# A change to a kernel

A Trainium2 kernel in raw Bass. Each change is traced through the code before it is run; then its result is given, and at the end why.

## The inputs

The reference program's inputs, by name, type and shape:

~~~text
x: float32 [50000, 256]
src: int32 [75000]
dst: int32 [75000]
L0_gnn_W0: float32 [256, 256]
L0_gnn_b0: float32 [256]
L0_gnn_W1: float32 [256, 256]
L0_gnn_b1: float32 [256]
L0_gnn_W2: float32 [256, 256]
L0_gnn_b2: float32 [256]
L0_ffn_W_fx: float32 [256, 512]
L0_ffn_b_fx: float32 [512]
L0_ffn_W_x: float32 [256, 512]
L0_ffn_b_x: float32 [512]
L0_ffn_W_slice: float32 [64, 64]
L0_ffn_b_slice: float32 [64]
L0_ffn_W_q: float32 [64, 64]
L0_ffn_W_k: float32 [64, 64]
L0_ffn_W_v: float32 [64, 64]
L0_ffn_W_out: float32 [512, 256]
L0_ffn_b_out: float32 [256]
L0_ffn_temperature: float32 [1, 8, 1, 1]
~~~

## The kernel

This version passes the check below. Parts that the changes do not touch are left out, as marked.

~~~python
import concourse.bass as bass
from concourse import mybir
from contextlib import ExitStack
P = 128
FP32 = mybir.dt.float32
FP16 = mybir.dt.float16
I32 = mybir.dt.int32
ALU = mybir.AluOpType
ACT = mybir.ActivationFunctionType
AX = mybir.AxisListType
BANK = 512
PAD = 1 << 16
EPS = 1e-5
class Turn:
    def __init__(self, g, at, unroll, end):
        self.g, self.at, self.unroll, self.end = g, at, unroll, end
        self.n = at if g is None else g * unroll + at
    def plus(self, d):
        return Turn(self.g, self.at + d, self.unroll, self.end)
    def slot(self, buffers):
        return self.at % buffers
    def uses(self, buffers):
        before = self.at // buffers
        return before if self.g is None else self.g * (self.unroll // buffers) + before
    def reused(self, buffers):
        return self.at >= buffers
    def exists(self):
        return self.g is not None or 0 <= self.at < self.end
# ... lines 29 to 31 left out
def steps(eng, lo, hi, unroll, end=None, behind=0, ahead=0):
    end = hi if end is None else end
    first = min(max(lo, BUFFERS + behind), hi)
    rounds = max(min(hi, end - 1 - ahead) - first, 0) // unroll
    rounds = rounds if rounds > 1 else 0
    for n in range(lo, first):
        yield Turn(None, n, unroll, end)
    if rounds:
        with eng.Fori(0, rounds) as g:
            for u in range(unroll):
                yield Turn(g, first + u, unroll, end)
    for n in range(first + rounds * unroll, hi):
        yield Turn(None, n, unroll, end)
def at(t, d, op):
    if t.plus(d).exists():
        op(t.plus(d))
class Chain:
    def __init__(self, eng, sem):
        self.eng, self.sem, self.base, self.count = eng, sem, 0, 0
    def at(self, base):
        self.base, self.count = base, 0
    def link(self, ins):
        self.mark(ins)
        self.wait()
# ... lines 56 to 58 left out
    def wait(self):
        self.eng.wait_ge(self.sem, self.base + self.count)
class Phase(ExitStack):
    count = 0
    def __init__(self, nc):
# ... lines 64 to 67 left out
        self.passed = nc.alloc_semaphore(f"passed_{self.number}")
        self.semaphores.append(self.passed)
# ... lines 70 to 75 left out
def wait_apart(eng, sem, value, passed):
    eng.wait_ge(sem, value)
    eng.sem_inc(passed, 1)
def spread(ap, shape_ap):
    return bass.AP(ap.tensor, ap.offset, [[0, P]] + list(shape_ap))
def gnn_ffn(nc, x, src, dst, gw, gb, W_fx, b_fx, W_x, b_x, W_slice, b_slice, W_q, W_k, W_v,
            W_out, b_out, temperature, out):
    Phase.count = 0
    N, D = x.shape
    E = src.shape[0]
    NT = -(-N // P)
    NP = NT * P
# ... lines 88 to 93 left out
    KE = -(-E // P)
# ... lines 95 to 97 left out
    SCALE = float(C) ** -0.5
    assert D == 256 and C == 64 and INNER == 512 and NT <= 391 + 120 and NT > 12
    tables = [nc.dram_tensor(f"features_{l}", (NP, D), FP32).ap() for l in range(LAYERS)]
    node_sums = nc.dram_tensor("node_sums", (NP + P, D), FP32).ap()
    x2_dram = nc.dram_tensor("x2_rows", (NP, D), FP32).ap()
    w_dram = nc.dram_tensor("slice_weights", (NP, INNER), FP32).ap()
    dinv_dram = nc.dram_tensor("dinv_rows", (NP, 1), FP32).ap()
    def rows(ap, t, count=P):
        return ap[bass.ds(t.n * P, count), :]
    ctx = ExitStack()
    with ctx:
        def sb(name, shape, dt=FP32, c=ctx):
            name = f"{name}_{c.number}" if c is not ctx else name
            return c.enter_context(nc.sbuf_tensor(name, shape, dt))
# ... lines 112 to 116 left out
        def sem(name, phase):
            handle = nc.alloc_semaphore(f"{name}_{phase.number}")
            phase.semaphores.append(handle)
            return handle
        ident = sb("ident", [P, P])
        W = max(NT, P)
        iota_i = sb("iota_i", [P, W], I32)
        iota = sb("iota", [P, W])
        iota_h = sb("iota_h", [P, W], FP16)
        before_h = sb("before_h", [P, P], FP16)
        not_before_h = sb("not_before_h", [P, P], FP16)
        ones_h = sb("ones_h", [P, P], FP16)
        zero_h = sb("zero_h", [P, P], FP16)
# ... lines 130 to 133 left out
        lane = sb("lane", [P, 1])
# ... lines 135 to 144 left out
        wout_sb = sb("wout_sb", [C, H, D])
        bout_sb = sb("bout_sb", [P, D])
        temp_sb = sb("temp_sb", [P, H])
        rtemp = sb("rtemp", [P, H])
        wlog = sb("wlog", [P, FC, INNER])
        blog = sb("blog", [P, INNER])
        wxT = sb("wxT", [C, FC, H, P])
        bxw = sb("bxw", [C, H, P])
        dinv = sb("dinv", [P, NT])
        cinv = sb("cinv", [P, NT])
# ... lines 155 to 160 stand in the diff
        dst_f = sb("dst_f", [P, KE])
        other = sb("other", [P, KE])
        overflow_i = sb("overflow_i", [P, 1], I32)
        token_sum = sb("token_sum", [P, IC, D])
        mix = sb("mix", [P, IC, D])
        weight_sum = sb("weight_sum", [P, INNER])
        with Phase(nc) as c:
            loaded = sem("weights_loaded", c)
            made = sem("constants_made", c)
            xT_done = sem("wx_transposed", c)
# ... lines 171 to 177 left out
            with nc.Block() as block:
# ... lines 179 to 194 left out
                def _(sp):
                    for to, frm in pairs:
                        sp.dma_start(to, frm).then_inc(loaded, 16)
# ... lines 198 to 201 left out
                def _(pool):
                    ch = Chain(pool, made)
                    ch.mark(nc.gpsimd.iota(iota_i[:], pattern=[[1, W]], base=0, channel_multiplier=0))
                    ch.mark(nc.gpsimd.iota(lane_i[:], pattern=[[0, 1]], base=0, channel_multiplier=1))
# ... lines 206 to 209 left out
                    ch.mark(nc.gpsimd.tensor_copy(iota[:], iota_i[:]))
                    ch.mark(nc.gpsimd.tensor_copy(iota_h[:], iota_i[:]))
                    ch.mark(nc.gpsimd.tensor_copy(lane[:], lane_i[:]))
                    ch.mark(nc.gpsimd.affine_select(out=ident[:], in_=ident[:], compare_op=ALU.not_equal,
                                                    fill=1.0, base=0, pattern=[[-1, P]], channel_multiplier=1))
                    ch.mark(nc.gpsimd.affine_select(out=before_h[:], in_=before_h[:], compare_op=ALU.is_gt,
                                                    fill=0.0, base=0, pattern=[[1, P]], channel_multiplier=-1))
# ... lines 217 to 219 left out
                    ch.mark(nc.gpsimd.affine_select(out=earlier[:], in_=earlier[:], compare_op=ALU.is_gt,
                                                    fill=0.0, base=0, pattern=[[-1, P]], channel_multiplier=1))
# ... lines 222 to 246 left out
                def _(dve):
# ... lines 248 to 265 left out
                    for f in range(FC):
                        dve.wait_ge(log_done, H + (f + 1) * H)
                        ch.link(nc.vector.tensor_tensor(heads(wlog[:, f, :]), heads(psW[:]), scale, ALU.mult))
                    ch.link(nc.vector.tensor_tensor(heads(blog[:]), heads(blog[:]), scale, ALU.mult))
        with Phase(nc) as c:
            slot_keys = [sb(f"slot_keys{i}", [P, NT], c=c) for i in range(2)]
            deg = sb("deg", [P, NT], c=c)
            src_tile = sb("src_tile", [P, KE], c=c)
            src_lane = sb("src_lane", [P, KE], c=c)
            self_lane = sb("self_lane", [P, KE], c=c)
            key1 = sb("key1", [P, KE], c=c)
            key2 = sb("key2", [P, KE], c=c)
# ... lines 278 to 288 stand in the diff
            rank_key2 = sb("rank_key2", [P, 2, P], FP16, c)
            counts = sb("counts", [P, NT], c=c)
            most = sb("most", [P, 1], c=c)
            over = sb("over", [P, 1], c=c)
            dec = [sb(f"dec{i}", [P, NT], I32, c) for i in range(3)]
            valid = sb("valid", [P, NT], c=c)
            fa = sb("fa", [P, NT], c=c)
            fb = sb("fb", [P, NT], c=c)
            ps_rank = [ps(f"ps_rank{i}", [P, NT], c=c) for i in range(2)]
            ps_deg = ps("ps_deg", [P, NT], c=c)
            ps_self = ps("ps_self", [P, NT], c=c)
            ps_key = [ps(f"ps_key{i}", [P, NT], c=c) for i in range(2)]
            cleared = sem("edges_cleared", c)
            edges_in = sem("edges_in", c)
# ... lines 303 to 308 stand in the diff
            keys_made = sem("rank_keys_made", c)
            counted = sem("column_counted", c)
            swept = sem("sweep_done", c)
            v_ch = sem("vector_chain_e", c)
            with nc.Block() as block:
                @block.gpsimd
# ... lines 315 to 320 stand in the diff
                    for to, frm in ((src_i, src), (dst_i, dst)):
                        sp.dma_start(to[0:EFULL, :], frm[0:EFULL * KE].rearrange("(p k) -> p k", k=KE)).then_inc(edges_in, 16)
                        if EREST:
                            sp.dma_start(to[EFULL:EFULL + 1, 0:EREST],
                                         frm[EFULL * KE:E].rearrange("(a k) -> a k", a=1)).then_inc(edges_in, 16)
                    sp.wait_ge(edges_in, 64 if EREST else 32)
# ... lines 327 to 336 stand in the diff
                @block.tensor
                def _(pe):
                    pe.wait_ge(split, 1)
                    for bank in (*ps_rank, ps_deg, ps_self, *ps_key):
                        nc.tensor.matmul(bank[:], zero_h[:], iota_h[:, :NT], start=True, stop=False,
# ... lines 342 to 364 stand in the diff
                    last.then_inc(swept, 1)
                @block.vector
                def _(dve):
                    ch = Chain(dve, v_ch)
                    dve.wait_ge(edges_in, 64 if EREST else 32)
                    V = nc.vector
                    def part(to, frm, op0, a, op1=None, b=None):
                        ch.link(V.tensor_scalar(scratch_i[:], frm[:], a, b, op0, *((op1,) if op1 else ())))
                        ch.link(V.tensor_copy(to[:], scratch_i[:]))
                    ch.link(V.tensor_copy(src_f[:], src_i[:]))
                    ch.link(V.tensor_copy(dst_f[:], dst_i[:]))
                    ch.link(V.tensor_tensor(other[:], src_f[:], dst_f[:], ALU.not_equal))
                    part(src_tile, src_i, ALU.logical_shift_right, 7)
                    part(src_lane, src_i, ALU.bitwise_and, P - 1)
                    ch.link(V.tensor_scalar(scratch_f[:], other[:], -1.0, 1.0, ALU.mult, ALU.add))
                    ch.link(V.scalar_tensor_tensor(self_lane[:], src_lane[:], 1.0, scratch_f[:], ALU.add, ALU.mult))
                    ch.link(V.tensor_scalar_add(self_lane[:], self_lane[:], -1.0))
                    part(key1, dst_i, ALU.logical_shift_right, 7)
                    part(key2, src_i, ALU.logical_shift_right, 5, ALU.bitwise_and, 3)
                    ch.link(V.scalar_tensor_tensor(key1[:], key1[:], 4.0, key2[:], ALU.mult, ALU.add))
                    ch.link(V.scalar_tensor_tensor(key1[:], key1[:], 1.0, other[:], ALU.add, ALU.mult))
                    part(key2, dst_i, ALU.bitwise_and, P - 1)
                    part(scratch_f, src_i, ALU.bitwise_and, 31)
                    ch.link(V.scalar_tensor_tensor(key2[:], key2[:], 32.0, scratch_f[:], ALU.mult, ALU.add))
                    ch.link(V.scalar_tensor_tensor(key2[:], key2[:], -2048.0, other[:], ALU.add, ALU.mult))
                    V.tensor_scalar_min(src_f[:], src_f[:], float(NP - 1)).then_inc(v_ch, 1)
                    V.tensor_scalar_min(dst_f[:], dst_f[:], float(NP - 1)).then_inc(v_ch, 1)
                    ch.count += 2
                    ch.wait()
# ... lines 394 to 421 stand in the diff
                                     (slot_keys[1], ps_key[1]), (counts, ps_rank[0])):
                        ch.mark(V.tensor_copy(to[:], bank[:]))
                    ch.wait()
                    ch.link(V.tensor_reduce(most[:], counts[:], AX.X, ALU.max))
                    ch.link(V.tensor_scalar(over[:], most[:], float(P), None, ALU.is_gt))
                    ch.link(V.tensor_copy(overflow_i[:], over[:]))
                    ch.link(V.tensor_scalar(valid[:], slot_keys[0][:], 0.0, None, ALU.is_gt))
                    ch.link(V.tensor_scalar(fa[:], slot_keys[0][:], -1.0, 0.0, ALU.add, ALU.max))
                    ch.link(V.tensor_copy(dec[0][:], fa[:]))
# ... lines 431 to 440 stand in the diff
                    ch.link(V.tensor_scalar(dec[1][:], dec[1][:], 31, None, ALU.bitwise_and))
                    ch.link(V.tensor_copy(slot_node[:], dec[0][:]))
                    ch.link(V.tensor_copy(fb[:], dec[1][:]))
                    ch.link(V.scalar_tensor_tensor(slot_node[:], slot_node[:], 32.0, fb[:], ALU.mult, ALU.add))
                    ch.link(V.scalar_tensor_tensor(slot_node[:], slot_node[:], 1.0, valid[:], ALU.add, ALU.mult))
                    ch.link(V.tensor_scalar_add(slot_node[:], slot_node[:], -1.0))
                    ch.link(V.tensor_scalar(fb[:], iota[:, :NT], float(P), lane[:], ALU.mult, ALU.add))
                    ch.link(V.tensor_tensor(fb[:], fb[:], fa[:], ALU.subtract))
                    ch.link(V.scalar_tensor_tensor(fa[:], fb[:], over[:], fa[:], ALU.mult, ALU.add))
                    ch.link(V.tensor_copy(slot_row[:], fa[:]))
                    ch.link(V.tensor_scalar(fb[:], slot_node[:], -1.0, lane[:], ALU.mult, ALU.add))
                    ch.link(V.scalar_tensor_tensor(slot_node[:], fb[:], over[:], slot_node[:], ALU.mult, ALU.add))
                    ch.link(V.tensor_scalar(fa[:], deg[:], 0.0, None, ALU.is_gt))
                    ch.link(V.tensor_scalar(fb[:], deg[:], 1.0, None, ALU.max))
                    ch.link(V.tensor_copy(deg[:], fa[:]))
                    ch.link(V.tensor_copy(dinv[:], fb[:]))
                    ch.link(V.tensor_copy(cinv[:], deg[:]))
        with Phase(nc) as c:
            dst_tile = sb("dst_tile", [P, KE], c=c)
            dst_lane = sb("dst_lane", [P, KE], c=c)
            scratch_i = sb("scratch_i2", [P, KE], I32, c)
            column = sb("column", [P, 4], I32, c)
            value = [sb(f"value{i}", [P, 1], c=c) for i in range(4)]
            hot_tile = sb("hot_tile32", [P, 2, NT], c=c)
            hot_lane = sb("hot_lane32", [P, 2, P], c=c)
            zero = sb("zero32", [P, P], c=c)
# ... lines 467 to 472 stand in the diff
            powered = sem("powered", c)
            masked = sem("masked", c)
            turned = sem("turned", c)
            copied = sem("turned_copied", c)
            written = sem("dinv_written", c)
            col_ready = sem("column_copied", c)
            got = [sem(f"value_in{i}", c) for i in range(4)]
# ... lines 480 to 485 stand in the diff
                @block.gpsimd
# ... lines 487 to 502 stand in the diff
                    def turn(frm, base):
                        for k, (lo, w) in enumerate(CH):
                            if base + k:
                                pe.wait_ge(copied, base + k)
                            nc.tensor.transpose(ps_t[0:w, :], frm[:, lo:lo + w], ident[:]).then_inc(turned, 1)
                    pe.wait_ge(masked, 1)
# ... lines 509 to 521 stand in the diff
                    ch = Chain(dve, v_ch)
                    dve.wait_ge(powered, 1)
                    V.tensor_tensor(dinv[:], raised[:], cinv[:], ALU.mult).then_inc(masked, 1)
                    for k, (lo, w) in enumerate(CH):
                        dve.wait_ge(turned, k + 1)
                        V.tensor_copy(by_tile[0:w, k, :], ps_t[0:w, :]).then_inc(copied, 1)
                    ch.link(V.memset(zero[:], 0.0))
                    ch.link(V.tensor_scalar(scratch_i[:], dst_i[:], 7, None, ALU.logical_shift_right))
                    ch.link(V.tensor_copy(dst_tile[:], scratch_i[:]))
# ... lines 531 to 548 stand in the diff
                @block.sync
                def _(sp):
                    view = dinv_dram.rearrange("(t p) a -> t (p a)", p=P)
                    for k, (lo, w) in enumerate(CH):
# ... lines 553 to 558 stand in the diff
                KE=KE, NP=NP, D=D, node_sums=node_sums, src_i=src_i, dst_i=dst_i, src_f=src_f,
                other=other, ident=ident, earlier=earlier, lane=lane,
                overflow_i=overflow_i), sb, ps, sem)
            layer(nc, l, l == LAYERS - 1, dict(
                NT=NT, D=D, FC=FC, H=H, C=C, IC=IC, INNER=INNER, LAST=LAST, N=N, table=tables[l],
                after=tables[l + 1] if l + 1 < LAYERS else None, x=x, x2_dram=x2_dram, w_dram=w_dram,
                ident=ident, iota=iota, minus_half=minus_half, eps=eps, slot_row=slot_row,
                slot_node=slot_node, selfs=selfs, dinv=dinv, cinv=cinv,
                w=gw_sb[:, l, :, :], b=gb_sb[:, l, :], wlog=wlog, blog=blog, token_sum=token_sum,
                weight_sum=weight_sum, node_sums=node_sums, overflow_i=overflow_i), sb, ps, sem)
# ... lines 569 to 571 left out
        spread_back(nc, dict(NT=NT, D=D, IC=IC, INNER=INNER, LAST=LAST, N=N, x2_dram=x2_dram, w_dram=w_dram,
                             out=out, ident=ident, mix=mix, bout_sb=bout_sb), sb, ps, sem)
def flagged(eng, overflow_i):
    return eng.value_load(overflow_i[0:1, 0:1], min_val=0, max_val=1)
def tile_rows(ap, t, count=P):
    return ap[bass.ds(t.n * P, count), :]
def layer_norm_pass(nc, x, to, NT, LAST, D, minus_half, eps, cinv, sb, sem):
    B, T = 4, 4
    NG = -(-NT // T)
    with Phase(nc) as c:
# ... lines 582 to 595 left out
        def group(ap, t):
            return ap[bass.ds(t.n * (T * P), T * P), :].rearrange("(j p) n -> p j n", p=P)
        def tiles(t):
            return T if t.g is not None or t.at < NG - 1 else NT - (NG - 1) * T
        with nc.Block() as block:
            @block.sync
            def _(sp):
                sp.wait_ge(cleared, 1)
                for t in steps(sp, 0, NG, B, ahead=0):
                    b = t.slot(B)
                    if t.reused(B):
                        sp.wait_ge(y_done, t.plus(1 - B).n)
                    if t.g is not None or t.at < NG - 1:
# ... lines 609 to 614 left out
            def _(pool):
# ... lines 616 to 618 left out
                for t in steps(pool, 0, NG, B):
# ... lines 620 to 626 left out
                    nc.gpsimd.tensor_tensor(s, s, cinv[:, bass.ds(t.n * T, k)], ALU.mult).then_inc(scale_done, 1)
            @block.vector
            def _(dve):
                def statistics(t):
                    b = t.slot(B)
                    dve.wait_ge(x_in[b], t.uses(B) * 16 + 16 * (1 if tiles(t) == T or t.g is not None else tiles(t)))
# ... lines 633 to 635 left out
                def aggregate(t):
                    b = t.slot(B)
                    wait_apart(dve, stats_done, t.n + 1, c.passed)
# ... lines 639 to 641 left out
                def normalise(t):
                    b = t.slot(B)
                    dve.wait_ge(scale_done, t.n + 1)
                    if t.reused(B):
                        dve.wait_ge(y_out[b], t.uses(B) * 16)
# ... lines 647 to 655 left out
            def _(act):
                for t in steps(act, 0, NG, B):
                    b = t.slot(B)
                    act.wait_ge(y_done, t.n + 1)
                    if t.g is not None or t.at < NG - 1:
                        act.dma_start(group(to, t), y[:, b, :, :]).then_inc(y_out[b], 16)
# ... lines 662 to 667 left out
def general_pass(nc, l, table, k, sb, ps, sem):
    KE, NP, D, node_sums = k["KE"], k["NP"], k["D"], k["node_sums"]
    src_i, dst_i, src_f, other, ident = k["src_i"], k["dst_i"], k["src_f"], k["other"], k["ident"]
    with Phase(nc) as c:
# ... lines 672 to 697 left out
        with nc.Block() as block:
            @block.sync
            def _(sp):
                with sp.If(flagged(sp, k["overflow_i"]) > 0):
                    sp.wait_ge(zeroed, 1)
                    with sp.Fori(0, NP // P + 1) as i:
                        sp.dma_start(node_sums[bass.ds(i * P, P), :], zero[:]).then_inc(clear, 16)
                    sp.wait_ge(clear, (NP // P + 1) * 16)
            @block.gpsimd
            def _(pool):
                with pool.If(flagged(pool, k["overflow_i"]) > 0):
                    pool.wait_ge(clear, (NP // P + 1) * 16)
                    with pool.Fori(0, KE) as n:
                        wait_apart(pool, row_made, n * 2 + 1, c.passed)
                        nc.gpsimd.tensor_copy(col[:, 0:1], dst_i[:, bass.ds(n, 1)]).then_inc(index, 1)
                        nc.gpsimd.tensor_copy(col[:, 1:2], row_f[:, 0:1]).then_inc(index, 1)
                        wait_apart(pool, index, n * 3 + 2, c.passed)
                        for to, frm, i, s in ((feat, table, 0, in_feat), (have, node_sums, 1, in_have)):
                            nc.gpsimd.indirect_dma_start(
                                out=to[:], out_offset=None, in_=frm[:, :],
                                in_offset=bass.IndirectOffsetOnAxis(ap=col[:, i:i + 1], axis=0)).then_inc(s, 16)
                        wait_apart(pool, row_made, n * 2 + 2, c.passed)
                        nc.gpsimd.tensor_copy(col[:, 2:3], row_f[:, 1:2]).then_inc(index, 1)
                        wait_apart(pool, index, n * 3 + 3, c.passed)
                        wait_apart(pool, sums_made, n + 1, c.passed)
                        nc.gpsimd.indirect_dma_start(
                            out=node_sums[:, :], out_offset=bass.IndirectOffsetOnAxis(ap=col[:, 2:3], axis=0),
                            in_=new[:], in_offset=None).then_inc(scattered, 16)
                        pool.wait_ge(scattered, n * 16 + 16)
            @block.vector
            def _(dve):
                V = nc.vector
                with dve.If(flagged(dve, k["overflow_i"]) > 0):
                    V.memset(zero[:], 0.0).then_inc(zeroed, 1)
                    with dve.Fori(0, KE) as n:
                        ch = Chain(dve, v_ch)
                        ch.at(n * 7)
                        V.tensor_copy(row_f[:, 0:1], src_f[:, bass.ds(n, 1)]).then_inc(row_made, 1)
# ... lines 736 to 744 left out
                        ch.link(V.tensor_scalar(row_f[:, 1:2], row_f[:, 1:2], k["lane"][:], None, ALU.add))
# ... lines 746 to 748 left out
                        V.tensor_scalar(feat[:], feat[:], other[:, bass.ds(n, 1)], None, ALU.mult).then_inc(scaled, 1)
# ... lines 750 to 761 left out
def layer(nc, l, fused, k, sb, ps, sem):
    NT, D, FC, H, C, IC, INNER, LAST = (k[n] for n in ("NT", "D", "FC", "H", "C", "IC", "INNER", "LAST"))
    ident, iota, dinv = k["ident"], k["iota"], k["dinv"]
    B = BUFFERS
    with Phase(nc) as c:
# ... lines 767 to 774 left out
        ps_sum = [ps(f"ps_sum{l}_{i}", [P, D], c=c) for i in range(2)]
# ... lines 776 to 782 left out
        sums = sem("sums_done", c)
# ... lines 784 to 824 left out
        def scale_own(eng, make, t):
            b = t.slot(B)
            eng.wait_ge(own_in[b], t.uses(B) * 16 + 16)
            if t.reused(B):
                eng.wait_ge(sums, t.plus(1 - B).n)
            make(scaled_own[:, b, :], own[:, b, :], k["selfs"][:, bass.ds(t.n, 1)]).then_inc(own_scaled, 1)
        with nc.Block() as block:
            @block.sync
            def _(sp):
                sp.wait_ge(cleared, B + 1)
                def load_own(t):
                    b = t.slot(B)
                    if t.reused(B):
                        sp.wait_ge(own_scaled, t.plus(1 - B).n)
                    sp.dma_start(own[:, b, :], tile_rows(k["table"], t)).then_inc(own_in[b], 16)
                def load_x(t):
                    b, n = t.slot(B), t.rows(LAST)
                    if t.reused(B):
                        sp.wait_ge(y_done, t.plus(1 - B).n)
# ... lines 844 to 867 left out
            def _(pool):
                over = flagged(pool, k["overflow_i"])
# ... lines 870 to 889 left out
                def program(source):
                    def gather(t):
                        b = t.slot(B)
                        if t.reused(B):
                            wait_apart(pool, sums, t.plus(1 - B).n, c.passed)
                        nc.gpsimd.tensor_copy(row[:, b:b + 1], k["slot_row"][:, bass.ds(t.n, 1)]).then_inc(row_made, 1)
                        wait_apart(pool, row_made, t.n + 1, c.passed)
                        nc.gpsimd.indirect_dma_start(
                            out=others[b][:], out_offset=None, in_=source[0:NT * P, :],
                            in_offset=bass.IndirectOffsetOnAxis(ap=row[:, b:b + 1], axis=0),
# ... lines 900 to 913 left out
            def _(pe):
                def aggregate(t):
# ... lines 916 to 918 left out
                    if t.reused(2):
                        pe.wait_ge(sums_copied, t.plus(-1).n)
                    for f in range(FC):
# ... lines 922 to 924 left out
                        if f == 0:
                            pe.wait_ge(others_in[q], t.uses(B) * 16 + 16)
                        last = nc.tensor.matmul(ps_sum[b][:, part], others[q][:, part], pick[:, q, :],
                                                start=False, stop=True)
                    last.then_inc(sums, 1)
                def project(t):
                    b = t.slot(2)
                    pe.wait_ge(sums_copied, t.n + 1)
                    if t.reused(2):
                        pe.wait_ge(z_done, t.plus(-1).n)
# ... lines 935 to 974 left out
            def _(dve):
                V = nc.vector
                def pick_others(t):
                    b = t.slot(B)
                    if t.reused(B):
                        dve.wait_ge(sums, t.plus(1 - B).n)
                    V.tensor_scalar(pick[:, b, :], iota[:, :P], k["slot_node"][:, bass.ds(t.n, 1)], None,
                                    ALU.is_equal).then_inc(picks, 1)
                def with_bias(t):
                    b = t.slot(2)
                    dve.wait_ge(outs_done, t.n + 1)
                    if t.reused(2) and not fused:
                        dve.wait_ge(y_done, t.plus(-1).n)
# ... lines 988 to 991 left out
                def statistics(t):
# ... lines 993 to 995 left out
                    dve.wait_ge(x_in[q], t.uses(B) * 16 + 16)
                    if t.reused(B):
                        dve.wait_ge(y_out[q], t.uses(B) * 16)
# ... lines 999 to 1002 left out
                    wait_apart(dve, stats_done, t.n + 1, c.passed)
                    V.bn_aggr(mv[:, b, :], stats[:, b, :]).then_inc(var_done, 1)
                def normalise(t):
                    b, q = t.slot(2), t.slot(B)
                    dve.wait_ge(rstd_done, t.n + 1)
                    if t.reused(B):
                        dve.wait_ge(tokens_done, t.plus(1 - B).n)
                    V.tensor_scalar(xn[:, q, :], y[:, q, :], mv[:, b, 0:1], rstd[:, b, :], ALU.subtract,
                                    ALU.mult).then_inc(xn_done, 1)
                def bias_and_max(t):
                    b = t.slot(2)
                    dve.wait_ge(logits_done, t.n + 1)
                    if t.reused(2):
                        dve.wait_ge(exp_done, t.plus(-1).n * H)
# ... lines 1017 to 1019 left out
                def divide(t):
# ... lines 1021 to 1024 left out
                    if t.reused(B):
                        dve.wait_ge(w_out[q], t.uses(B) * 16)
                        dve.wait_ge(wsum_done, t.plus(1 - B).n + 1)
                        dve.wait_ge(tokens_done, t.plus(1 - B).n)
                    V.tensor_tensor(heads(w[:, q, :]), heads(ex[:, b, :]),
                                    rtot[:, b, :].unsqueeze(2).to_broadcast([P, H, C]), ALU.mult).then_inc(w_done, 1)
# ... lines 1031 to 1048 left out
            def _(act):
                def copy_sums(t):
                    b = t.slot(2)
                    act.wait_ge(sums, t.n + 1)
                    if t.reused(2):
                        act.wait_ge(outs_done, t.plus(-1).n)
                    nc.scalar.activation(sumT[:, b, :], ps_sum[b], ACT.Copy).then_inc(sums_copied, 1)
                def relu(t):
                    b, q = t.slot(2), t.slot(B)
                    act.wait_ge(z_done, t.n + 1)
                    if t.reused(B):
                        act.wait_ge(y_out[q], t.uses(B) * 16)
                    nc.scalar.activation(y[:, q, :], z[:, b, :], ACT.Relu,
                                         scale=k["cinv"][:, bass.ds(t.n, 1)]).then_inc(y_done, 1)
                def copy_turned(t):
                    b = t.slot(2)
                    act.wait_ge(turned, t.n + 1)
                    if t.reused(2):
                        act.wait_ge(logits_done, t.plus(-1).n)
                    nc.scalar.activation(xnT[:, b, :], ps_T[:], ACT.Copy).then_inc(turned_copied, 1)
                def exponentials(t):
                    b = t.slot(2)
                    act.wait_ge(max_done, t.n + 1)
                    if t.reused(2):
                        act.wait_ge(w_done, t.plus(-1).n)
                    for h in range(H):
                        part = slice(h * C, (h + 1) * C)
                        nc.scalar.activation(ex[:, b, part], lg[:, b, part], ACT.Exp, bias=nmx[:, b, h:h + 1],
                                             accum_out=tot[:, b, h:h + 1]).then_inc(exp_done, 1)
# ... lines 1078 to 1090 left out
def slices(nc, k, sb, ps, sem):
    D, FC, H, C, IC, INNER = (k[n] for n in ("D", "FC", "H", "C", "IC", "INNER"))
# ... lines 1093 to 1209 left out
def spread_back(nc, k, sb, ps, sem):
    NT, D, IC, INNER, LAST = (k[n] for n in ("NT", "D", "IC", "INNER", "LAST"))
    with Phase(nc) as c:
# ... lines 1213 to 1228 left out
        with nc.Block() as block:
            @block.sync
            def _(sp):
                for t in steps(sp, 0, NT, U):
                    b = t.slot(4)
                    if t.reused(4):
                        sp.wait_ge(turned, t.plus(-3).n)
                        sp.wait_ge(biased, t.plus(-3).n)
# ... lines 1237 to 1239 left out
            def _(pe):
                def turn(t):
                    b = t.slot(2)
                    pe.wait_ge(w_in[t.slot(4)], t.uses(4) * 16 + 16)
                    if t.reused(2):
                        pe.wait_ge(copied, t.plus(-1).n)
# ... lines 1246 to 1249 left out
                def mixing(t):
                    b = t.slot(2)
                    pe.wait_ge(copied, t.n + 1)
                    if t.reused(2):
                        pe.wait_ge(o_done, t.plus(-1).n)
# ... lines 1255 to 1264 left out
            def _(act):
                def copy(t):
                    b = t.slot(2)
                    act.wait_ge(turned, t.n + 1)
                    if t.reused(2):
                        act.wait_ge(mixed, t.plus(-1).n)
# ... lines 1271 to 1283 left out
            def _(dve):
                def bias(t):
                    dve.wait_ge(x_in[t.slot(4)], t.uses(4) * 16 + 16)
                    if t.reused(2):
                        dve.wait_ge(o_done, t.plus(-1).n)
                    nc.vector.tensor_tensor(xb[:, t.slot(2), :], x2[:, t.slot(4), :], k["bout_sb"][:],
                                            ALU.add).then_inc(biased, 1)
                def add(t):
                    dve.wait_ge(mixed, t.n + 1)
                    dve.wait_ge(biased, t.n + 1)
                    if t.reused(4):
                        dve.wait_ge(o_out[t.slot(4)], t.uses(4) * 16)
                    nc.vector.tensor_tensor(o[:, t.slot(4), :], ps_o[t.slot(2)][:], xb[:, t.slot(2), :],
                                            ALU.add).then_inc(o_done, 1)
# ... lines 1298 to 1320 left out
~~~

## The check

Each version is built for the chip and then run in the instruction-level simulator with its race detector on. The run must end, and the outputs must be finite and agree with the reference within bounds. A version can fail by a data race, a semaphore race, a deadlock, NaN or inf, wrong values, a read of memory that it has not written, or a refusal by the build. The simulator fills memory that was never written with NaN and refuses most reads of bytes that still belong to an earlier tile.

## Change 1, to the kernel above

~~~diff
--- before.py
+++ after.py
@@ -155,6 +155,8 @@
         selfs = sb("selfs", [P, NT])
         slot_row = sb("slot_row", [P, NT], I32)
         slot_node = sb("slot_node", [P, NT])
+        slot_tile = sb("slot_tile", [P, NT])
+        slot_lane = sb("slot_lane", [P, NT])
         src_i = sb("src_i", [P, KE], I32)
         dst_i = sb("dst_i", [P, KE], I32)
         src_f = sb("src_f", [P, KE])
@@ -278,11 +280,12 @@
             scratch_i = sb("scratch_i", [P, KE], I32, c)
             scratch_f = sb("scratch_f", [P, KE], c=c)
             tile_hot = sb("tile_hot", [P, 4, NT], FP16, c)
-            lane_hot = sb("lane_hot", [P, 2, P], FP16, c)
-            self_hot = sb("self_hot", [P, 2, P], FP16, c)
-            before_o = sb("before_o", [P, 2, P], FP16, c)
-            not_before_o = sb("not_before_o", [P, 2, P], FP16, c)
-            all_o = sb("all_o", [P, 2, P], FP16, c)
+            lane_hot = sb("lane_hot", [P, 4, P], FP16, c)
+            self_hot = sb("self_hot", [P, 4, P], FP16, c)
+            before_o = sb("before_o", [P, 4, P], FP16, c)
+            not_before_o = sb("not_before_o", [P, 4, P], FP16, c)
+            all_o = sb("all_o", [P, 4, P], FP16, c)
+            self_col = sb("self_col", [P, 4], c=c)
             rank = sb("rank", [P, 2], c=c)
             picked = sb("picked", [P, 2, NT], c=c)
             rank_key1 = sb("rank_key1", [P, 2, P], FP16, c)
@@ -303,6 +306,8 @@
             split = sem("edges_split", c)
             tile_hot_made = sem("tile_hot_made", c)
             lane_hot_made = sem("lane_hot_made", c)
+            self_col_made = sem("self_col_made", c)
+            self_hot_made = sem("self_hot_made", c)
             masks_made = sem("rank_masks_made", c)
             ranked = sem("prefix_in_psum", c)
             rank_read = sem("rank_read", c)
@@ -315,6 +320,15 @@
                 def _(pool):
                     nc.gpsimd.memset(src_i[:], PAD).then_inc(cleared, 1)
                     nc.gpsimd.memset(dst_i[:], PAD).then_inc(cleared, 1)
+                    pool.wait_ge(split, 1)
+                    for t in steps(pool, 0, KE, 4):
+                        b = t.slot(4)
+                        if t.reused(4):
+                            wait_apart(pool, counted, t.plus(-3).n, c.passed)
+                        nc.gpsimd.tensor_copy(self_col[:, b:b + 1], self_lane[:, bass.ds(t.n, 1)]).then_inc(self_col_made, 1)
+                        wait_apart(pool, self_col_made, t.n + 1, c.passed)
+                        nc.gpsimd.tensor_scalar(self_hot[:, b, :], iota[:, :P], self_col[:, b:b + 1], None,
+                                                ALU.is_equal).then_inc(self_hot_made, 1)
                 @block.sync
                 def _(sp):
                     sp.wait_ge(cleared, 2)
@@ -327,10 +341,10 @@
                 @block.scalar
                 def _(act):
                     act.wait_ge(split, 1)
-                    for t in steps(act, 0, KE, 2):
-                        b = t.slot(2)
-                        if t.reused(2):
-                            act.wait_ge(counted, t.plus(-1).n)
+                    for t in steps(act, 0, KE, 4):
+                        b = t.slot(4)
+                        if t.reused(4):
+                            act.wait_ge(counted, t.plus(-3).n)
                         for to, frm in ((before_o, before_h), (not_before_o, not_before_h), (all_o, ones_h)):
                             nc.scalar.activation(to[:, b, :], frm[:], ACT.Copy,
                                                  scale=other[:, bass.ds(t.n, 1)]).then_inc(masks_made, 1)
@@ -342,23 +356,30 @@
                                          skip_group_check=True)
                     def add(bank, lhs, rhs):
                         return nc.tensor.matmul(bank[:], lhs, rhs, start=False, stop=False, skip_group_check=True)
-                    def finish(t):
-                        b = t.slot(2)
-                        pe.wait_ge(rank_read, t.n + 1)
-                        add(ps_rank[b], not_before_o[:, b, :], tile_hot[:, t.slot(4), :])
-                        pe.wait_ge(keys_made, (t.n + 1) * 2)
-                        add(ps_key[0], rank_key1[:, b, :], tile_hot[:, t.slot(4), :])
-                        add(ps_key[1], rank_key2[:, b, :], tile_hot[:, t.slot(4), :]).then_inc(counted, 1)
-                    for t in steps(pe, 0, KE, 4):
-                        b, hot = t.slot(2), tile_hot[:, t.slot(4), :]
+                    def count(t):
+                        q, hot = t.slot(4), tile_hot[:, t.slot(4), :]
                         pe.wait_ge(tile_hot_made, t.n + 1)
                         pe.wait_ge(masks_made, (t.n + 1) * 3)
-                        add(ps_rank[b], before_o[:, b, :], hot).then_inc(ranked, 1)
-                        add(ps_rank[1 - b], all_o[:, b, :], hot)
-                        pe.wait_ge(lane_hot_made, (t.n + 1) * 2)
-                        add(ps_deg, lane_hot[:, b, :], hot)
-                        add(ps_self, self_hot[:, b, :], hot)
-                        finish(t)
+                        add(ps_rank[t.slot(2)], before_o[:, q, :], hot).then_inc(ranked, 1)
+                        pe.wait_ge(lane_hot_made, t.n + 1)
+                        add(ps_deg, lane_hot[:, q, :], hot)
+                        pe.wait_ge(self_hot_made, t.n + 1)
+                        add(ps_self, self_hot[:, q, :], hot)
+                    def finish(t):
+                        b, q = t.slot(2), t.slot(4)
+                        pe.wait_ge(rank_read, t.n + 1)
+                        add(ps_rank[b], not_before_o[:, q, :], tile_hot[:, q, :])
+                        if t.plus(1).exists():
+                            q1 = t.plus(1).slot(4)
+                            add(ps_rank[b], all_o[:, q1, :], tile_hot[:, q1, :])
+                        pe.wait_ge(keys_made, (t.n + 1) * 2)
+                        add(ps_key[0], rank_key1[:, b, :], tile_hot[:, q, :])
+                        add(ps_key[1], rank_key2[:, b, :], tile_hot[:, q, :]).then_inc(counted, 1)
+                    for t in steps(pe, 0, KE + 1, 4, end=KE, behind=1):
+                        at(t, 0, count)
+                        if t.g is None and t.at == 0:
+                            add(ps_rank[1], all_o[:, 0, :], tile_hot[:, 0, :])
+                        at(t, -1, finish)
                     for bank in (*ps_rank, ps_deg, ps_self, *ps_key):
                         last = nc.tensor.matmul(bank[:], zero_h[:], iota_h[:, :NT], start=False, stop=True,
                                                 skip_group_check=True)
@@ -394,28 +415,31 @@
                     ch.link(V.tensor_copy(src_i[:], src_f[:]))
                     V.tensor_copy(dst_i[:], dst_f[:]).then_inc(split, 1)
                     base = ch.count
-                    for t in steps(dve, 0, KE, 4):
-                        b = t.slot(2)
-                        ch.at(base + t.n)
+                    def hots(t):
+                        q = t.slot(4)
                         if t.reused(4):
                             dve.wait_ge(counted, t.plus(-3).n)
-                        V.tensor_scalar(tile_hot[:, t.slot(4), :], iota_h[:, :NT], src_tile[:, bass.ds(t.n, 1)], None,
+                        V.tensor_scalar(tile_hot[:, q, :], iota_h[:, :NT], src_tile[:, bass.ds(t.n, 1)], None,
                                         ALU.is_equal).then_inc(tile_hot_made, 1)
-                        if t.reused(2):
-                            dve.wait_ge(counted, t.plus(-1).n)
-                        for to, frm in ((lane_hot, src_lane), (self_hot, self_lane)):
-                            V.tensor_scalar(to[:, b, :], iota_h[:, :P], frm[:, bass.ds(t.n, 1)], None,
-                                            ALU.is_equal).then_inc(lane_hot_made, 1)
+                        V.tensor_scalar(lane_hot[:, q, :], iota_h[:, :P], src_lane[:, bass.ds(t.n, 1)], None,
+                                        ALU.is_equal).then_inc(lane_hot_made, 1)
+                    def slots(t):
+                        b = t.slot(2)
                         dve.wait_ge(tile_hot_made, t.n + 1)
                         dve.wait_ge(ranked, t.n + 1)
                         V.tensor_tensor_reduce(out=picked[:, b, :], in0=ps_rank[b][:], in1=tile_hot[:, t.slot(4), :],
                                                scale=1.0, scalar=0.0, op0=ALU.mult, op1=ALU.add,
                                                accum_out=rank[:, b:b + 1]).then_inc(rank_read, 1)
                         dve.wait_ge(rank_read, t.n + 1)
+                        if t.reused(2):
+                            dve.wait_ge(counted, t.plus(-1).n)
                         V.tensor_scalar(rank_key1[:, b, :], iota_h[:, :P], rank[:, b:b + 1],
                                         key1[:, bass.ds(t.n, 1)], ALU.is_equal, ALU.mult).then_inc(keys_made, 1)
                         V.tensor_scalar(rank_key2[:, b, :], iota_h[:, :P], rank[:, b:b + 1],
                                         key2[:, bass.ds(t.n, 1)], ALU.is_equal, ALU.mult).then_inc(keys_made, 1)
+                    for t in steps(dve, -2, KE, 4, end=KE, ahead=2):
+                        at(t, 2, hots)
+                        at(t, 0, slots)
                     dve.wait_ge(swept, 1)
                     ch.at(base)
                     for to, bank in ((deg, ps_deg), (selfs, ps_self), (slot_keys[0], ps_key[0]),
@@ -431,10 +455,11 @@
                     ch.link(V.tensor_scalar(fb[:], slot_keys[1][:], 2048.0, None, ALU.add))
                     ch.link(V.tensor_copy(dec[1][:], fb[:]))
                     ch.link(V.tensor_scalar(dec[2][:], dec[0][:], 2, None, ALU.logical_shift_right))
-                    ch.link(V.tensor_copy(fa[:], dec[2][:]))
+                    ch.link(V.tensor_copy(slot_tile[:], dec[2][:]))
                     ch.link(V.tensor_scalar(dec[2][:], dec[1][:], 5, None, ALU.logical_shift_right))
-                    ch.link(V.tensor_copy(fb[:], dec[2][:]))
-                    ch.link(V.scalar_tensor_tensor(fa[:], fa[:], float(P), fb[:], ALU.mult, ALU.add))
+                    ch.link(V.tensor_copy(slot_lane[:], dec[2][:]))
+                    ch.link(V.scalar_tensor_tensor(fa[:], slot_tile[:], float(P), slot_lane[:], ALU.mult,
+                                                   ALU.add))
                     ch.link(V.scalar_tensor_tensor(fa[:], fa[:], -float(PAD * 8), valid[:], ALU.add, ALU.mult))
                     ch.link(V.tensor_scalar(fa[:], fa[:], float(PAD * 8), None, ALU.add))
                     ch.link(V.tensor_scalar(dec[0][:], dec[0][:], 3, None, ALU.bitwise_and))
@@ -467,6 +492,9 @@
             raised = sb("raised", [P, NT], c=c)
             mask = sb("mask", [P, NT], c=c)
             by_tile = sb("by_tile", [P, -(-NT // P), P], c=c)
+            near = sb("near", [P, 4, P], c=c)
+            picked = sb("picked_dinv", [P, 2, P], c=c)
+            slot_value = sb("slot_value", [P, 2], c=c)
             ps_sum = ps("ps_sum", [P, NT], c=c)
             ps_t = ps("ps_t", [P, P], c=c)
             ready = sem("edges_ready", c)
@@ -480,6 +508,11 @@
             hots = sem("hot32_made", c)
             summed = sem("column_summed", c)
             cdone = sem("cdeg_done", c)
+            near_in = [sem(f"near_in{i}", c) for i in range(4)]
+            value_made = sem("value_made", c)
+            closed = sem("sums_closed", c)
+            maskd = sem("sums_masked", c)
+            sums = sb("sums", [P, NT], c=c)
             v_ch = sem("vector_chain_c", c)
             CH = [(k, min(P, NT - k)) for k in range(0, NT, P)]
             with nc.Block() as block:
@@ -487,16 +520,17 @@
                 def _(pool):
                     nc.gpsimd.tensor_tensor(raised[:], dinv[:], minus_half[:], ALU.pow).then_inc(powered, 1)
                     pool.wait_ge(written, 16 * len(CH))
-                    for t in steps(pool, 0, KE, 4):
-                        b = t.slot(4)
-                        if t.reused(4):
-                            wait_apart(pool, hots, t.plus(-3).n * 2, c.passed)
-                        nc.gpsimd.tensor_copy(column[:, b:b + 1], src_i[:, bass.ds(t.n, 1)]).then_inc(col_ready, 1)
-                        wait_apart(pool, col_ready, t.n + 1, c.passed)
-                        nc.gpsimd.indirect_dma_start(
-                            out=value[b][:], out_offset=None, in_=dinv_dram[:, :],
-                            in_offset=bass.IndirectOffsetOnAxis(ap=column[:, b:b + 1], axis=0)).then_inc(got[b], 16)
-                    pool.wait_ge(cdone, 1)
+                    with pool.If(flagged(pool, overflow_i) > 0):
+                        for t in steps(pool, 0, KE, 4):
+                            b = t.slot(4)
+                            if t.reused(4):
+                                wait_apart(pool, hots, t.plus(-3).n * 2, c.passed)
+                            nc.gpsimd.tensor_copy(column[:, b:b + 1], src_i[:, bass.ds(t.n, 1)]).then_inc(col_ready, 1)
+                            wait_apart(pool, col_ready, t.n + 1, c.passed)
+                            nc.gpsimd.indirect_dma_start(
+                                out=value[b][:], out_offset=None, in_=dinv_dram[:, :],
+                                in_offset=bass.IndirectOffsetOnAxis(ap=column[:, b:b + 1], axis=0)).then_inc(got[b], 16)
+                    pool.wait_ge(maskd, 2)
                     nc.gpsimd.tensor_tensor(raised[:], cinv[:], minus_half[:], ALU.pow).then_inc(powered, 1)
                 @block.tensor
                 def _(pe):
@@ -509,13 +543,19 @@
                     turn(dinv, 0)
                     pe.wait_ge(ready, 1)
                     nc.tensor.matmul(ps_sum[:], zero[:], iota[:, :NT], start=True, stop=False, skip_group_check=True)
-                    for t in steps(pe, 0, KE, 2):
-                        b = t.slot(2)
-                        pe.wait_ge(hots, (t.n + 1) * 2)
-                        nc.tensor.matmul(ps_sum[:], hot_lane[:, b, :], hot_tile[:, b, :], start=False, stop=False,
-                                         skip_group_check=True).then_inc(summed, 1)
+                    def add_columns(columns):
+                        for t in steps(pe, 0, columns, 2):
+                            b = t.slot(2)
+                            pe.wait_ge(hots, (t.n + 1) * 2)
+                            nc.tensor.matmul(ps_sum[:], hot_lane[:, b, :], hot_tile[:, b, :], start=False, stop=False,
+                                             skip_group_check=True).then_inc(summed, 1)
+                    over = flagged(pe, overflow_i)
+                    with pe.If(over > 0):
+                        add_columns(KE)
+                    with pe.If(over < 1):
+                        add_columns(NT)
                     nc.tensor.matmul(ps_sum[:], zero[:], iota[:, :NT], start=False, stop=True,
-                                     skip_group_check=True).then_inc(summed, 1)
+                                     skip_group_check=True).then_inc(closed, 1)
                 @block.vector
                 def _(dve):
                     V = nc.vector
@@ -531,18 +571,43 @@
                     ch.link(V.tensor_scalar(scratch_i[:], dst_i[:], P - 1, None, ALU.bitwise_and))
                     V.tensor_copy(dst_lane[:], scratch_i[:]).then_inc(ready, 1)
                     dve.wait_ge(ready, 1)
-                    for t in steps(dve, 0, KE, 4):
+                    def hot_matrices(t, tile, lane, values):
                         b = t.slot(2)
                         if t.reused(2):
                             dve.wait_ge(summed, t.plus(-1).n)
-                        V.tensor_scalar(hot_tile[:, b, :], iota[:, :NT], dst_tile[:, bass.ds(t.n, 1)], None,
+                        V.tensor_scalar(hot_tile[:, b, :], iota[:, :NT], tile[:, bass.ds(t.n, 1)], None,
                                         ALU.is_equal).then_inc(hots, 1)
-                        dve.wait_ge(got[t.slot(4)], t.uses(4) * 16 + 16)
-                        V.tensor_scalar(hot_lane[:, b, :], iota[:, :P], dst_lane[:, bass.ds(t.n, 1)],
-                                        value[t.slot(4)][:], ALU.is_equal, ALU.mult).then_inc(hots, 1)
-                    dve.wait_ge(summed, KE + 1)
-                    ch.link(V.tensor_scalar(mask[:], ps_sum[:], 0.0, None, ALU.is_gt))
-                    V.tensor_scalar(cinv[:], ps_sum[:], 1e-30, None, ALU.max).then_inc(cdone, 1)
+                        V.tensor_scalar(hot_lane[:, b, :], iota[:, :P], lane[:, bass.ds(t.n, 1)],
+                                        values, ALU.is_equal, ALU.mult).then_inc(hots, 1)
+                    def slot_dinv(t):
+                        b, q = t.slot(2), t.slot(4)
+                        dve.wait_ge(near_in[q], t.uses(4) * 16 + 16)
+                        if t.reused(2):
+                            dve.wait_ge(hots, t.plus(-1).n * 2)
+                        V.scalar_tensor_tensor(out=picked[:, b, :], in0=iota[:, :P],
+                                               scalar=slot_node[:, bass.ds(t.n, 1)], in1=near[:, q, :],
+                                               op0=ALU.is_equal, op1=ALU.mult,
+                                               accum_out=slot_value[:, b:b + 1]).then_inc(value_made, 1)
+                    over = flagged(dve, overflow_i)
+                    with dve.If(over > 0):
+                        for t in steps(dve, 0, KE, 4):
+                            dve.wait_ge(got[t.slot(4)], t.uses(4) * 16 + 16)
+                            hot_matrices(t, dst_tile, dst_lane, value[t.slot(4)][:])
+                        dve.wait_ge(closed, 1)
+                        ch.link(V.tensor_copy(sums[:], ps_sum[:]))
+                    with dve.If(over < 1):
+                        for t in steps(dve, -1, NT, 4, end=NT, ahead=1):
+                            at(t, 1, slot_dinv)
+                            if t.exists():
+                                dve.wait_ge(value_made, t.n + 1)
+                                hot_matrices(t, slot_tile, slot_lane, slot_value[:, t.slot(2):t.slot(2) + 1])
+                        ch.link(V.tensor_tensor(sums[:], selfs[:], dinv[:], ALU.mult))
+                        dve.wait_ge(closed, 1)
+                        V.tensor_tensor(sums[:], sums[:], ps_sum[:], ALU.add).then_inc(cdone, 1)
+                        dve.wait_ge(cdone, 1)
+                    V.tensor_scalar(mask[:], sums[:], 0.0, None, ALU.is_gt).then_inc(maskd, 1)
+                    V.tensor_scalar(cinv[:], sums[:], 1e-30, None, ALU.max).then_inc(maskd, 1)
+                    dve.wait_ge(maskd, 2)
                     dve.wait_ge(powered, 2)
                     V.tensor_tensor(cinv[:], raised[:], mask[:], ALU.mult).then_inc(masked, 1)
                     dve.wait_ge(masked, 2)
@@ -553,6 +618,13 @@
                         sp.wait_ge(copied, k + 1)
                         sp.dma_start(view[lo:lo + w, :], by_tile[0:w, k, :]).then_inc(written, 16)
                     sp.wait_ge(written, 16 * len(CH))
+                    with sp.If(flagged(sp, overflow_i) < 1):
+                        flat = dinv_dram.rearrange("n a -> (n a)")
+                        for t in steps(sp, 0, NT, 4):
+                            q = t.slot(4)
+                            if t.reused(4):
+                                sp.wait_ge(value_made, t.plus(-3).n)
+                            sp.dma_start(near[:, q, :], flat[bass.ds(t.n * P, P)].partition_broadcast(P)).then_inc(near_in[q], 16)
         layer_norm_pass(nc, x, tables[0], NT, LAST, D, minus_half, eps, cinv, sb, sem)
         for l in range(LAYERS):
             general_pass(nc, l, tables[l], dict(
~~~

### Trace

1. The diff, in order.
   - Persistent `slot_tile` and `slot_lane` [P, NT] are added.
   - Phase 2: `lane_hot`, `self_hot`, `before_o`, `not_before_o` and `all_o` go from 2 to 4 slots. `self_col` [P, 4] and semaphores `self_col_made`, `self_hot_made` are new.
   - Pool builds `self_hot`. Scalar masks move to 4 slots.
   - The tensor queue is split into `count` and `finish`, one turn apart, and the `all_o` add moves.
   - The vector queue is split into `hots` (two ahead) and `slots`. The wait on `counted` moves below the rank reduction.
   - The decode writes `slot_tile` and `slot_lane`.
   - Phase 3: `near`, `picked`, `slot_value`, `sums`, `near_in`, `value_made`, `closed` and `maskd` are new. Pool, PE, DVE and SP branch on `overflow_i`. `cdone` moves into one branch.

2. Pool's `self_hot`. For t = 0..3 there is no reuse wait. At t = 4 Pool waits for `counted` >= 1, which is `finish(0)`, issued after `count(0)` read `self_hot[:, 0, :]`. The copy into `self_col` is followed by `wait_apart(pool, self_col_made, t.n + 1, ...)`, so its bytes are not read early. `self_lane` is written before `split`, which Pool awaits. All operands are in SBUF, which GpSimd may use. PE waits `self_hot_made, t.n + 1`. Closed.

3. Do the rank banks still hold the right prefixes? PE order is count(0), `all_o[0]` into bank 1, count(1), finish(0), count(2), finish(1). Bank 1 at count(1) holds all of edge 0 plus before(1). `finish(0)` adds not_before(0) and all(1) to bank 0, so count(2) sees edges 0 and 1 there. On the last turn, `finish(KE - 1)` skips the next column because `exists()` is false. Inside the runtime loop `min(KE + 1, KE - 1)` bounds the turns, so t+1 always exists there. Bank 0 ends with every non-self edge once.

4. Can PE write a bank that DVE reads? DVE reads bank t % 2 after `ranked` reaches t+1. PE then writes the other bank in `count(t+1)`, and touches the first again only after `pe.wait_ge(rank_read, t.n + 1)`. `ps_deg` and `ps_self` are separate allocations not read until `swept`. No collision.

5. The moved `counted` wait: is `rank[:, b:b + 1]` overwritten while the keys of t-2 still read it? `ranked` = t+1 comes from `count(t)`, issued after `finish(t-2)`, which waited `keys_made` >= (t-1)*2. The keys of t-2 are therefore finished. `rank_key1` and `rank_key2` keep their wait, `counted` >= t-1, before being written.

6. Does the lookahead stall? DVE from -2 runs hots(0), hots(1), hots(2), slots(0). A middle turn t = 10 calls hots(12), waiting `counted` >= 9, which is finish(8). That needs count(9) and keys(8), both fed by earlier DVE work; masks(9) wait only for `counted` >= 6. The last turns drop `hots` through `exists()`. Progress holds.

7. Decode. `key1 - 1` shifted right by 2 gives the destination tile, and `key2 + 2048` shifted right by 5 gives the destination lane. An empty slot gives tile 0, lane 64, but `slot_node` = -1, so nothing matches in `near` and its one-hot contribution is expected to be zero. Self edges have `other` = 0 and return through `selfs * dinv`. Values agree in intent.

8. Phase 3 loads. SP waits for all of `written`, then loads `near[:, q, :]`. The first four need no wait; t = 4 waits `value_made` >= 1. `near_in[q]` is one semaphore per slot, and DVE waits `uses * 16 + 16`, the full count the Trainium skill's DMA page requires for landed data. `slot_value` slot b is rewritten at t only after `hots` >= (t-1)*2, the reads by t-2. Closed.

9. Phase 3 PE. `add_columns(KE)` or `add_columns(NT)` runs according to the flag, matching the number of `hots` pairs in the corresponding DVE branch. The closing matmul raises `closed` once in either case, and DVE reads `ps_sum` only after it.

10. The vector chain across the two branches: what number does each link wait for? `Chain` is a Python object; `link` is `self.mark(ins)` then `self.wait()`, and `wait` uses `self.base + self.count`. The body of `mark` is left out, but `then_inc(v_ch, 1)` with `ch.count += 2` for two instructions in phase 2 shows the convention: one increment, one count.
    - Before the branches the printed links are memset `zero`, the shift by 7, the copy to `dst_tile`, and the mask with `P - 1`. That makes four, so count = 4 and `v_ch` reaches 4.
    - `with dve.If(over > 0):` traces `ch.link(V.tensor_copy(sums[:], ps_sum[:]))`. Python count becomes 5, with a wait for 5.
    - `with dve.If(over < 1):` traces `ch.link(V.tensor_tensor(sums[:], selfs[:], dinv[:], ALU.mult))`. Count becomes 6, with a wait for 6.

11. Both `with` bodies are traced at build time, but only one runs. With the flag at 1, `v_ch` goes 4 to 5 and the wait for 5 passes. With the flag at 0, the copy is skipped, the multiply raises `v_ch` to 5, and DVE waits for 6. Is there a reset by `ch.at`? None is printed between the branches. Could another engine raise `v_ch`? Pool, PE and SP increment only their named semaphores in the printed code, and the later `Chain` increments belong to other phases. The missing increment belongs to the untaken branch, so it never arrives.

12. What stands behind that wait: the add into `sums`, `cdone` and both `maskd` increments. Pool waits `maskd` 2 and never makes the second `powered`. PE and SP can finish their loops, but the block cannot end. The order before it is sound: the slot loop completes its NT turns, then the multiply runs, then the queue stops for good.

13. Is flag 0 the case that runs? `over` is set only where a source tile has more than 128 non-self edges. The new slot path and the gather by `slot_row` serve the other case, so an input without overflow is the expected one. The input itself is not printed, which leaves a small doubt: an overflowing graph would miss the stall.

14. Ranking. The phase 2 pipelining closes everywhere it was traced, and the new buffers are written before they are read. The chain count in step 11 stalls every schedule once the flag is 0. The forecast is a hang in phase 3, with DVE waiting for `v_ch` = 6 while it stands at 5.

Verdict before the run: it deadlocks (chance of passing: 7 in 100).

### Result

The version deadlocked.

~~~text
DeadlockException: Deadlock detected!
simulate(): machine quiescent with 6 timeline(s) still parked — deadlock:
  The program has branches, so an instruction said to be still to come may never run.
  Core 0: DVE is stuck at I-1518 (EventSemaphore, just before kernel.py:606): vector_chain_c_3 (Sem122) is 5 and must be >= 6. DVE I-1362 (TensorCopy, kernel.py:597) would have added 1, but DVE has gone past it and it hasn't run.
  Core 0: SP is stuck at I-1621 (EventSemaphore, just after kernel.py:627): barrier_Pool_Activation_PE_DVE_SP_release (Sem97) is 0 and must be >= 1. PL I-1624 (EventSemaphore, just before kernel.py:73) would add 4, but comes 4 instructions after I-1138, where PL is stuck; 19 more instructions would add to it.
  Core 0: PE is stuck at I-1617 (EventSemaphore, just after kernel.py:557): barrier_Pool_Activation_PE_DVE_SP_release (Sem97) is 0 and must be >= 1. PL I-1624 (EventSemaphore, just before kernel.py:73) would add 4, but comes 4 instructions after I-1138, where PL is stuck; 19 more instructions would add to it.
  Core 0: PL is stuck at I-1138 (TensorTensor, kernel.py:534): sums_masked_3 (Sem121) is 0 and must be >= 2. DVE I-1522 (TensorScalarPtr, kernel.py:608) would add 1, but comes 3 instructions after I-1518, where DVE is stuck; 1 more instruction would add to it.
  Core 0: ACT is stuck at I-1615 (EventSemaphore): barrier_Pool_Activation_PE_DVE_SP_release (Sem97) is 0 and must be >= 1. PL I-1624 (EventSemaphore, just before kernel.py:73) would add 4, but comes 4 instructions after I-1138, where PL is stuck; 19 more instructions would add to it.
~~~

## Trying a fix

Steps 10 and 11 found this. The message shows `vector_chain_c_3` at 5 with 6 wanted; the missing increment is the skipped `V.tensor_copy(sums[:], ps_sum[:])`. The second branch needs its link counted from the value before either branch. No other printed chain spans two branches.

~~~diff
--- before.py
+++ after.py
@@ -590,4 +590,5 @@
                                                accum_out=slot_value[:, b:b + 1]).then_inc(value_made, 1)
                     over = flagged(dve, overflow_i)
+                    base = ch.count
                     with dve.If(over > 0):
                         for t in steps(dve, 0, KE, 4):
@@ -602,4 +603,5 @@
                                 dve.wait_ge(value_made, t.n + 1)
                                 hot_matrices(t, slot_tile, slot_lane, slot_value[:, t.slot(2):t.slot(2) + 1])
+                        ch.at(base)
                         ch.link(V.tensor_tensor(sums[:], selfs[:], dinv[:], ALU.mult))
                         dve.wait_ge(closed, 1)
~~~

Four links precede the branches, so `base` is 4 and each branch now raises the semaphore to 5 and waits for 5. No later link of this chain is printed in the phase. The patch adds no buffer or semaphore. The remaining risk is what the stall hid: the degree sums, `cinv` after the second `powered`, and the later passes, whose values have not yet been seen. The traced waits around them close, so a pass is likely. Chance of passing: 88 in 100.

The patched version passed the check.

The run confirms that starting the second arm from the saved count removes the stall, and that the phases behind it end with values within bounds; the patched version was not run on a chip. The patch cures the fault: the wait on the multiply stays, no order is added and nothing of the change is given up. The check took the arm without overflow, so the pass is no evidence for the overflow arm. No printed line shows another place to mend.

## Why change 1 failed

The deciding rule comes from the code and the message: a count kept in a Python object at build time includes both arms of a runtime branch, while the semaphore counts only the arm that executes. Before the change no link of this chain stood in a runtime branch or loop here, so the build-time count and the semaphore could not part. A chip would hang too, since nothing else printed raises `v_ch` (not run).

The trace in hindsight. Steps 10 and 11 decided it and hold. Step 12 also holds: the message finds Pool parked on `maskd` at 0 of 2, while PE and SP stand at the barrier.

Step 10 rested on the left-out body of `mark`; the message's "would have added 1" settles that increment. Step 13's doubt about the input is settled, because the `TensorCopy` of the overflow arm had not run. Step 7's "expected to be zero" was an inference about values, which the deadlocked run could not test; the pass of the patched version agrees with it within the bounds of the check. No second fault appeared.

To carry over. When a runtime branch is added around code that counts semaphore increments in a Python object at build time, recount each wait along each path that can run. Where the arms exclude each other, each starts from the count held before the branches, and a later wait that goes on from that count needs it to be right for whichever arm ran.
